# A change to a kernel

A Trainium2 kernel in raw Bass. Each change is traced through the code before it is run; then its result is given, and at the end why.

## The inputs

From the reference program:

~~~python
kernel_name = 'mk_perceiver_d1_seqx_r8_a4fb94'
~~~

The reference program's inputs, by name, type and shape:

~~~text
x: float32 [4, 128, 128]
ctx_1024: float32 [4, 2048, 128]
mask_1x1xSxS2_ff0: float32 [1, 1, 128, 2048]
L0_xattn_Wq: float32 [128, 128]
L0_xattn_bq: float32 [128]
L0_xattn_Wk: float32 [128, 128]
L0_xattn_bk: float32 [128]
L0_xattn_Wv: float32 [128, 128]
L0_xattn_bv: float32 [128]
L0_xattn_Wo: float32 [128, 128]
L0_xattn_bo: float32 [128]
L0_attn_W_in: float32 [128, 128]
L0_attn_W_out: float32 [128, 128]
L0_attn_Wp: float32 [384, 128]
L0_attn_bp: float32 [384]
L0_attn_alpha_log: float32 [128]
L0_attn_delta_bias: float32 [128]
L0_attn_log_gamma: float32 []
L0_ffn_w1: float32 [512, 128]
L0_ffn_b1: float32 [512]
L0_ffn_w2: float32 [128, 512]
L0_ffn_b2: float32 [128]
~~~

## The kernel

This version passes the check below. Parts that the changes do not touch are left out, as marked.

~~~python
import concourse.bass as bass
from concourse import mybir
from contextlib import ExitStack
import math
F32 = mybir.dt.float32
BF16 = mybir.dt.bfloat16
I32 = mybir.dt.int32
ALU = mybir.AluOpType
ACT = mybir.ActivationFunctionType
AX = mybir.AxisListType
P = 128
HEAD_COLS = 9
SQUARINGS = 24
SQ_PERIOD = 4
TINY = 1e-36
# ... lines 16 to 19 left out
def perceiver_block(nc, x, ctx_in, mask, Wq, bq, Wk, bk, Wv, bv, Wo, bo, W_in, W_out, Wp, bp,
                    alpha_log, delta_bias, log_gamma, w1, b1, w2, b2, ident_in, gather_in, head_rows_in, out):
    B, T, D = x.shape
    KEYS = ctx_in.shape[1]
    HEADS = 16
    HD = D // HEADS
    PAIRS = HEADS // 2
    CHUNKS = KEYS // 512
    KT = KEYS // P
    HID = w1.shape[0]
    HB = HID // P
    TOK = B * T
    UNITS = B * PAIRS * CHUNKS
    ALL_PAIRS = B * PAIRS
    ALL_CHUNKS = B * CHUNKS
    EARLY = CHUNKS
    FIRST = 2 * CHUNKS
    CTX_SLOTS = 6
    LEAD = 8
    WARM_UP = 7
# ... lines 40 to 45 stand in the diff
    ROWS = 2 * TRIPLE + HD
    ALL_ROWS = ROWS + PARTS
    HALF_ROWS = 64
    LOADS = 16 * 4
    BK, BQ, BV, ALPHA, DBIAS, BP0, B1_0, VECS = 0, 1, 2, 3, 4, 5, 8, 12
    ctx = ExitStack()
    with ctx:
# ... lines 53 to 58 left out
        ident = sb("ident", [P, P])
        ident_bf = sb("ident_bf", [P, P], BF16)
        gather = sb("gather", [P, 2 * HEAD_COLS])
        ones = sb("ones", [P, P])
        x_sb = sb("x_sb", [P, B, D])
        w_kv = sb("w_kv", [P, 3, D])
        w_nat = sb("w_nat", [P, 6, D])
        w1_nat = sb("w1_nat", [P, HB, D])
        w2_nat = sb("w2_nat", [P, HID])
        kvT = sb("kvT", [P, 3, D])
        wT = sb("wT", [P, 6, D])
        W_IN, W_OUT, W_O, W_P = 0, 1, 2, 3
        w1T = sb("w1T", [P, HB, P])
        w2T = sb("w2T", [P, HB, D])
        vec_nat = sb("vec_nat", [VECS, P])
        vec = sb("vec", [P, VECS])
# ... lines 75 to 88 left out
        q_all = sb("q_all", [P, PAIRS, B, T], BF16)
        ctx_buf = sb("ctx_buf", [P, CTX_SLOTS, 4, D])
        ctxT = sb("ctxT", [P, EARLY, 512])
        k_parts = sb("k_parts", [P, 3, B * KEYS], BF16)
        k_r1 = sb("k_r1", [P, 2, 512])
        k_32 = sb("k_32", [P, 4, 512])
        v_all = sb("v_all", [P, B * KT, HEADS * HEAD_COLS])
        k_rows = sb("k_rows", [P, 4, KEYS], BF16)
        q_max = sb("q_max", [P, 2, T], BF16)
# ... lines 98 to 100 left out
        max_cols = sb("max_cols", [P, 2, P], BF16)
        probs = sb("probs", [P, 4, 2, 512])
        oT_sb = sb("oT_sb", [P, 2, P])
        o_raw = sb("o_raw", [P, PAIRS, 2 * HEAD_COLS])
# ... lines 105 to 110 left out
        gram = sb("gram", [P, 2, P])
        power = sb("power", [P, 2, 2, P])
        sq_junk = sb("sq_junk", [P, 2, P])
        fro = sb("fro", [P, 2])
        fro_inv = sb("fro_inv", [P, 2])
# ... lines 116 to 120 left out
        ps = ctx.enter_context(nc.psum_tensor("ps", [P, 8, 512], F32))
        w_sgn, w_bin = (k_parts[:, a, 0:KEYS].bitcast(F32).rearrange("p (i n) -> p i n", n=P) for a in range(2))
# ... lines 123 to 129 left out
        ld = {n: sem("ld_" + n) for n in ("ident", "x", "x_rest", "wk", "wq", "wv", "vec_qk", "vec", "ssm", "w", "mlp",
# ... lines 131 to 133 left out
        ctxT_ready = sem("ctxT_ready")
        k_done = sem("k_done")
        v_done = sem("v_done")
# ... lines 137 to 141 left out
        sq_done = sem("sq_done")
        pow_ready = sem("pow_ready")
        fro_ready = sem("fro_ready")
        fro_summed = sem("fro_summed")
        fro_inv_ready = sem("fro_inv_ready")
        k_first = [sem(f"k_first{c}") for c in range(CHUNKS)]
# ... lines 148 to 155 left out
        turned = sem("turned")
        q_max_ready = sem("q_max_ready")
        keyscores_ready = sem("keyscores_ready")
        k32_ready = sem("k32_ready")
        v_half_ready = sem("v_half_ready")
# ... lines 161 to 163 left out
        oT_ready = sem("oT_ready")
        o_copied = sem("o_copied")
# ... lines 166 to 168 left out
        def once(name):
            return sems[name] if name in sems else sem(name)
        def wait(eng, s, value):
            if isinstance(value, int) and value <= 0:
                return
            eng.wait_ge(s, value)
# ... lines 175 to 179 left out
        def bank(h, i):
            return ps[:, 4 * h + i, :]
        def cols(h):
            return slice(HALF * h, HALF * h + HALF)
# ... lines 184 to 189 stand in the diff
            eng.dma_start(k_dram[b, :, :, 512 * c:512 * c + 512], k_parts[:, :, 512 * n:512 * n + 512]
                          ).then_inc(k_stored[b % 2] if b else k_first[c], 16)
        def load_half_pair(eng, i, h, keys, loaded):
            b, p = divmod(i, PAIRS)
            at, first = HALF_ROWS * h, 16 * p + HD * h
            n = keys.stop - keys.start
            triples = k_dram[b, first:first + HD, :, keys].rearrange("r i n -> (r i) n")
            eng.dma_start(k_rows[at:at + 2 * TRIPLE, i % 4, keys],
                          triples.unsqueeze(1).broadcast_to((TRIPLE, 2, n))).then_inc(loaded, 16)
            eng.dma_start(k_rows[at + 2 * TRIPLE:at + ROWS, i % 4, keys], k_dram[b, first:first + HD, 0, keys]
                          ).then_inc(loaded, 16)
        all_keys = slice(0, KEYS)
        first_tokens, rest_tokens = slice(0, T), slice(T, TOK)
# ... lines 203 to 210 left out
        def load_q(eng, tok, s):
            batches = slice(tok.start // T, tok.stop // T)
            for h in range(2):
                at = HALF_ROWS * h
                eng.dma_start(q_all[at:at + ROWS, :, batches, :].rearrange("r p b t -> r p (b t)"),
                              q_dram[:, h, 0:ROWS, tok].rearrange("p m t -> m p t")).then_inc(s, 16)
        @block.sync
        def _(sp):
            def load_ctx(n):
                wait(sp, ctx_turned, n - CTX_SLOTS + 1)
# ... lines 221 to 224 left out
            sp.dma_start(w_kv[:, 0, :], Wk).then_inc(ld["wk"], 16)
            for n in range(1, EARLY):
                load_ctx(n)
            sp.dma_start(w_kv[:, 1, :], Wv).then_inc(ld["wv"], 16)
            sp.dma_start(mask_sb[:, :], mask.rearrange("a b q k -> (a b q) k")).then_inc(ld["mask"], 16)
            for n in range(EARLY, CTX_SLOTS):
                load_ctx(n)
            def load_pair(i):
                wait(sp, keyscores_ready, 2 * CHUNKS * (i - 3))
# ... lines 234 to 252 left out
            sp.dma_start(w1_nat[:, :, :], w1.rearrange("(a p) d -> p a d", p=P)).then_inc(ld["mlp"], 16)
            sp.dma_start(w2_nat[:, :], w2).then_inc(ld["mlp"], 16)
            sp.dma_start(w_nat[:, W_IN, :], W_in).then_inc(ld["ssm"], 16)
            sp.dma_start(w_nat[:, W_OUT, :], W_out).then_inc(ld["ssm"], 16)
            store_chunk(EARLY)
            for i in range(4, ALL_PAIRS):
                if i % PAIRS == 0:
                    sp.wait_ge(k_stored[i // PAIRS % 2], 16 * CHUNKS * (2 if i // PAIRS == 3 else 1))
# ... lines 261 to 274 left out
                if i == PAIRS:
                    for v, at in ((bv, BV), (alpha_log, ALPHA), (delta_bias, DBIAS), (bp, BP0), (b1, B1_0)):
                        n = v.shape[0] // P
                        sp.dma_start(vec_nat[at:at + n, :], v.rearrange("(a p) -> a p", p=P)).then_inc(ld["vec"], 16)
                    sp.dma_start(w_nat[:, W_O, :], Wo).then_inc(ld["w"], 16)
                    sp.dma_start(w_nat[:, W_P:W_P + 3, :], Wp.rearrange("(a p) d -> p a d", p=P)).then_inc(ld["w"], 16)
# ... lines 281 to 286 left out
        def _(pe):
# ... lines 288 to 292 left out
            pe.wait_ge(ld["ident"], 16)
            def turn(dst, src):
                return pe.transpose(dst, src, ident[:, :])
            def turn_ctx(bank, n):
                pe.wait_ge(ctx_loaded[n % CTX_SLOTS], 16 * (n // CTX_SLOTS) + 16)
                for j in range(4):
                    t = turn(ps[:, bank, P * j:P * j + P], ctx_buf[:, n % CTX_SLOTS, j, :])
                t.then_inc(ctx_turned, 1)
            def project_k(bank, n):
                pe.wait_ge(ctxT_ready, n + 1)
                pe.matmul(ps[:, bank, :], kvT[:, 0, :], ctxT[:, n % EARLY, :], start=True, stop=True
                          ).then_inc(k_done, 1)
            def project_v(bank, n):
# ... lines 306 to 308 left out
                t.then_inc(v_done, 1)
# ... lines 310 to 314 left out
            pe.wait_ge(ld["wk"], 16)
            turn(ps[:, 2, 0:P], w_kv[:, 0, :])
            pe.wait_ge(ld["vec_qk"], 32)
            pe.transpose(ps[:, 2, 3 * P:3 * P + 2], vec_nat[0:2, :], ident[0:2, 0:2]).then_inc(once("kqv_turned"), 1)
# ... lines 319 to 321 left out
            pe.wait_ge(ld["wq"], 16)
            turn(ps[:, 2, P:2 * P], w_kv[:, 2, :]).then_inc(once("kqv_turned"), 1)
# ... lines 324 to 328 left out
            pe.matmul(ps[:, 2, 0:P], kvT[:, 2, :], xnT[:, 0:T], start=True, stop=True).then_inc(once("q_done"), 1)
# ... lines 330 to 332 left out
            pe.wait_ge(ld["wv"], 16)
            turn(ps[:, 3, P:2 * P], w_kv[:, 1, :]).then_inc(once("kqv_turned"), 1)
# ... lines 335 to 347 left out
            pe.wait_ge(ctxT_ready, 5)
# ... lines 349 to 366 left out
            def scores_allowed(u):
# ... lines 368 to 380 left out
                wait(pe, pmax_ready, u - 1)
# ... lines 382 to 393 left out
            def keyscores(u, h, masked):
                i, c = divmod(u, CHUNKS)
                if c == 0 and h == 0:
                    pe.wait_ge(q_max_ready, i + 1)
                if u < SPARE:
                    wait(pe, probs_ready, 2 * u - 1 + h)
                elif u == SPARE:
                    pe.wait_ge(pmax_ready, UNITS - 1)
                else:
                    pe.wait_ge(probs_ready, 2 * u - 3 + h)
                rows = slice(HALF_ROWS * h, HALF_ROWS * h + ALL_ROWS)
                for j in range(4):
                    dst = ps[:, key_bank(u, h), P * j:P * j + P]
                    if masked:
                        mask_key(dst, c, j, j == 0)
                    at = 512 * c + P * j
                    t = pe.matmul(dst, k_rows[rows, i % 4, at:at + P], q_max[rows, i % 2, :],
                                  start=not masked, stop=True, skip_group_check=masked)
                t.then_inc(keyscores_ready, 1)
            def pv(u):
                i, c = divmod(u, CHUNKS)
                if c == 0:
                    wait(pe, oT_ready, i)
                    if i == 0:
# ... lines 418 to 423 stand in the diff
                    for h in range(2):
                        at = 32 * (2 * (j % 2) + h)
                        t = pe.matmul(ps[at:at + HEAD_COLS, 6, 0:P],
                                      v_all[:, KT * (i // PAIRS) + 4 * c + j, first + HEAD_COLS * h:
                                            first + HEAD_COLS * h + HEAD_COLS],
                                      probs[:, c, h, P * j:P * j + P],
                                      start=(c == 0 and j < 2), stop=(c == CHUNKS - 1 and j >= 2))
                t.then_inc(pv_done, 1)
            def turn_out(i):
                pe.wait_ge(oT_ready, i + 1)
                if i == 0:
                    pe.wait_ge(ld["rows"], 16 * 4)
                return pe.matmul(ps[:, 7, 384:384 + 2 * HEAD_COLS], oT_sb[:, i % 2, :], gather[:, :],
# ... lines 437 to 571 stand in the diff
            def early_k(n):
                pe.wait_ge(k32_ready, n - EARLY)
                project_k(5, n)
            def early_v(n):
                pe.wait_ge(v_ready, n)
                project_v(7, n)
            def attend(masked):
# ... lines 579 to 593 left out
                pe.matmul(ps[:, 6, T:TOK], kvT[:, 2, :], xnT[:, T:TOK], start=True, stop=True
# ... lines 595 to 598 left out
                turn_max(0).then_inc(turned, 1)
                scores(5, masked)
                pe.wait_ge(ctxT_ready, FIRST)
                pe.wait_ge(k32_ready, FIRST - EARLY)
# ... lines 603 to 606 left out
                pe.wait_ge(v_ready, FIRST)
                for g in range(UNITS):
                    i = g // CHUNKS
                    ahead = g + LEAD < UNITS
                    if ahead:
                        scores_allowed(g + LEAD)
                        half_scores(g + LEAD, 1, masked)
                    if g + 1 < UNITS:
                        keyscores(g + 1, 0, masked)
                    if ahead:
# ... lines 617 to 631 stand in the diff
                for b in halves[h]:
                    t = turn(bank(h, TURN)[:, P * (b % 2):P * (b % 2) + P], src[:, b, :])
                t.then_inc(s, 1)
            def by_token(h, at, lhsT, rhs, s):
# ... lines 636 to 639 left out
            def finish():
# ... lines 641 to 643 left out
                for h in range(2):
                    pe.wait_ge(once("oNT_ready"), h + 1)
                    by_token(h, PROJ, xnT, wT[:, W_O, :], once("attn_done"))
# ... lines 647 to 650 left out
                for h in range(2):
                    pe.wait_ge(once("lnT_ready"), h + 1)
                    pe.matmul(bank(h, RAW_DELTA)[:, 0:HALF], wT[:, W_P, :], xnT[:, cols(h)], start=True, stop=True
                              ).then_inc(once("ssm_done"), 1)
                for h in range(2):
                    for i in range(2):
                        t = pe.matmul(bank(h, RAW_BC)[:, HALF * i:HALF * i + HALF], wT[:, W_P + 1 + i, :],
# ... lines 658 to 677 left out
                def mlp_out(h, blocks):
                    for i in blocks:
                        pe.wait_ge(once("gelu_ready"), HB * h + i + 1)
# ... lines 681 to 692 left out
                mlp_out(0, range(2, HB)).then_inc(once("mlp_done"), 1)
                hidden(1)
                mlp_out(1, range(HB)).then_inc(once("mlp_done"), 1)
# ... lines 696 to 705 left out
        def _(act):
            act.dma_start(ident[:, :], ident_in).then_inc(ld["ident"], 16)
            rows = lambda v: v.rearrange("(a p) -> a p", p=P)
            for v, at in ((bk, BK), (bq, BQ)):
                act.dma_start(vec_nat[at:at + 1, :], rows(v)).then_inc(ld["vec_qk"], 16)
            act.dma_start(x_sb[:, 0, :], x[0]).then_inc(ld["x"], 16)
            act.dma_start(w_kv[:, 2, :], Wq).then_inc(ld["wq"], 16)
            act.dma_start(x_sb[:, 1:B, :], x[1:B].rearrange("b t d -> t b d")).then_inc(ld["x_rest"], 16)
            def copy(dst, src, s, n=1):
                act.activation(dst, src, ACT.Copy).then_inc(s, n)
            def copy_ctx(bank, n):
                act.wait_ge(ctx_turned, n + 1)
                copy(ctxT[:, n % EARLY, :], ps[:, bank, :], ctxT_ready)
            def first_k(n):
                act.wait_ge(k_done, n + 1)
                act.activation(k_parts[:, 0, 512 * n:512 * n + 512], ps[:, 4 + n % 2, :], ACT.Identity,
                               bias=vec[:, BK:BK + 1]).then_inc(k1_ready, 1)
            def whole_k(n):
                act.wait_ge(k_done, n + 1)
                act.activation(k_32[:, n % 4, :], ps[:, 5, :], ACT.Identity, bias=vec[:, BK:BK + 1]
                               ).then_inc(k32_ready, 1)
            def v_heads(tile, n):
                return v_all[:, tile:tile + n, :].rearrange("p t (h m) -> p (t h) m", m=HEAD_COLS)[:, :, 0:HD]
            def take_vall(bank, n):
                act.wait_ge(v_done, n + 1)
# ... lines 731 to 756 left out
            copy_ctx(4, 4)
# ... lines 758 to 762 left out
            for n in range(EARLY, FIRST):
                whole_k(n)
                if n + 1 < FIRST:
                    copy_ctx(4, n + 1)
                take_vall(7, n)
                if n == EARLY + 1:
                    act.wait_ge(once("xn_turned"), 2)
                    copy(xnT[:, T:TOK], ps[:, 6, T:TOK], once("qT_ready"))
            def exp_unit(u):
                wait(act, pv_done, u - 3)
                for h in range(2):
                    act.wait_ge(keyscores_ready, 2 * u + h + 1)
                    act.activation(probs[:, u % CHUNKS, h, :], ps[:, key_bank(u, h), :], ACT.Exp).then_inc(probs_ready, 1)
            def copy_out(i):
# ... lines 777 to 801 stand in the diff
                    act.wait_ge(fro_inv_ready, 2 * (k // SQ_PERIOD) + 2)
                    for w in range(2):
                        t = act.activation(power[:, (k + 1) % 2, w, :], ps[:, 7, P * w:P * w + P], ACT.Identity,
                                           scale=fro_inv[:, w:w + 1])
                        if w == 0:
                            t.then_inc(once("pow_half"), 1)
# ... lines 808 to 841 stand in the diff
            act.activation(sv[:, 1:2], sv[:, 0:1], ACT.Exp, scale=-1.0).then_inc(once("alpha_step"), 1)
            for h in range(2):
                act.wait_ge(once("oN_turned"), h + 1)
                act.activation(xnT[:, cols(h)], bank(h, TURN)[:, 0:HALF], ACT.Identity, bias=vec[:, BV:BV + 1]
                               ).then_inc(once("oNT_ready"), 1)
            for h in range(2):
                act.wait_ge(once("ln_turned"), h + 1)
                copy(xnT[:, cols(h)], bank(h, TURN)[:, 0:HALF], once("lnT_ready"))
            act.wait_ge(once("small_ready"), 1)
            for h in range(2):
                act.wait_ge(once("ssm_done"), h + 1)
                act.activation(SP_ABS[:, cols(h)], bank(h, RAW_DELTA)[:, 0:HALF], ACT.Abs, bias=sv[:, 5:6]
# ... lines 854 to 858 left out
            act.activation(sv[:, 2:3], sv[:, 1:2], ACT.Ln, bias=1.0).then_inc(once("alpha_step"), 1)
            for h in range(2):
                act.wait_ge(once("exp_ready"), h + 1)
                act.activation(SP_LN[:, cols(h)], SP_EXP[:, cols(h)], ACT.Ln, bias=1.0).then_inc(once("sp_ln_ready"), 1)
            def gate_tanh(h, i):
                act.wait_ge(once("ssm_done"), 2 + h + 1)
                act.activation((G_B, G_C)[i][:, cols(h)], bank(h, RAW_BC)[:, HALF * i:HALF * i + HALF], ACT.Tanh,
                               bias=vec[:, BP0 + 1 + i:BP0 + 2 + i]).then_inc(once("tanh_ready"), 1)
# ... lines 867 to 892 left out
            for h in range(2):
                act.wait_ge(once("ln_turned"), 2 + h + 1)
                copy(xnT[:, cols(h)], bank(h, TURN)[:, 0:HALF], once("lnT_ready"))
                for i in range(HB):
                    act.wait_ge(once("h_done"), 2 * h + i // 2 + 1)
                    act.activation(probs[:, i, 0, cols(h)], bank(h, HIDDEN + i // 2)[:, HALF * (i % 2):HALF * (i % 2) + HALF],
                                   ACT.Gelu, bias=vec[:, B1_0 + i:B1_0 + i + 1]).then_inc(once("gelu_ready"), 1)
        @block.gpsimd
        def _(gp):
            gp.memset(ones[:, :], 1.0).then_inc(once("ones_ready"), 1)
            gp.memset(neg_half[:, :], -0.5).then_inc(once("ones_ready"), 1)
            gp.memset(sv[:, 9:10], EPS).then_inc(once("pads_ready"), 1)
            def root_inv_halves(norm):
                for h in range(2):
                    two = slice(2 * h, 2 * h + 2)
# ... lines 908 to 910 left out
            gp.memset(q_all[:, :, :, :].rearrange("r p b q -> r (p b q)").bitcast(F32), 0.0
                      ).then_inc(once("q_all_zeroed"), 1)
            gp.memset(v_all[:, :, :].rearrange("p t (h m) -> p (t h) m", m=HEAD_COLS)[:, :, HD:HD + 1], 1.0
                      ).then_inc(once("pads_ready"), 1)
            gp.memset(max_cols[:, :, :], 0.0).then_inc(once("pads_ready"), 1)
# ... lines 916 to 923 left out
            def third(n):
                keys = slice(512 * n, 512 * n + 512)
                gp.wait_ge(k2_ready, n + 1)
                gp.tensor_tensor(k_parts[:, 2, keys], k_r1[:, n % 2, :], k_parts[:, 1, keys], ALU.subtract
                                 ).then_inc(k3_ready, 1)
            def split_k(n, step):
                m = n - EARLY
# ... lines 931 to 937 stand in the diff
                    gp.tensor_tensor(r1, k_all, k_parts[:, 0, keys], ALU.subtract).then_inc(split_k_step, 1)
                elif step == 2:
                    gp.wait_ge(split_k_step, 4 * m + 2)
# ... lines 941 to 946 left out
            w_halves = ((slice(0, HB), w1_nat[:, :, :].rearrange("p a d -> p (a d)")), (slice(HB, 2 * HB), w2_nat[:, :]))
            flat = lambda t, sl: t[:, sl, :].rearrange("p a d -> p (a d)")
            def binarise(c, half):
                sl, nat = w_halves[half]
                step = once("w_bin_step")
                if c == 0:
                    gp.wait_ge(once("w_neg_ready"), 4)
                    gp.tensor_tensor(flat(w_sgn, sl), flat(w_sgn, sl), flat(w_bin, sl), ALU.subtract).then_inc(step, 1)
                elif c == 1:
                    gp.wait_ge(step, half + 1)
                    gp.wait_ge(once("w_abs_ready"), 2)
                    if half == 0:
                        a = w_abs[:, 0:HB].unsqueeze(2).broadcast_to((P, HB, D))
                    else:
                        a = w_abs[:, HB:HB + 1].unsqueeze(2).broadcast_to((P, HB, D))
                    gp.tensor_tensor(w_bin[:, sl, :], w_sgn[:, sl, :], a, ALU.mult).then_inc(step, 1)
                elif c == 2:
                    gp.wait_ge(step, 2 + half + 1)
                    gp.tensor_tensor(flat(w_bin, sl), flat(w_bin, sl), nat, ALU.subtract).then_inc(step, 1)
                else:
                    gp.wait_ge(step, 4 + half + 1)
                    gp.tensor_tensor(flat(w_bin, sl), flat(w_bin, sl), nat, ALU.add).then_inc(once("w_bin_ready"), 1)
# ... lines 969 to 979 left out
            def split_max(i):
# ... lines 981 to 983 left out
                wait(gp, turned, i - 1)
# ... lines 985 to 992 left out
            for i in range(ALL_PAIRS):
                split_max(i)
                if i == 0:
                    spread = lambda v: v.rearrange("(a n) -> a n", a=1).broadcast_to((P, D))
                    gp.dma_start(bo_rows[:, :], spread(bo)).then_inc(ld["rows"], 16)
                    gp.dma_start(b2_rows[:, :], spread(b2)).then_inc(ld["rows"], 16)
                    gp.dma_start(log_gain[:, :], log_gamma.broadcast_to((P, 1))).then_inc(ld["rows"], 16)
                    gp.dma_start(gather[:, :], gather_in).then_inc(ld["rows"], 16)
# ... lines 1001 to 1010 left out
                if 24 <= i < 24 + B:
                    if i == 24:
                        gp.wait_ge(ld["rows"], 16 * 4)
                        gp.wait_ge(ld["x"], 16)
                        gp.wait_ge(ld["x_rest"], 16)
                    gp.tensor_tensor(x_bo[:, i - 24, :], x_sb[:, i - 24, :], bo_rows[:, :], ALU.add
                                     ).then_inc(once("x_bo_ready"), 1)
            gp.wait_ge(once("norm_step"), 2)
# ... lines 1019 to 1026 left out
        def _(dve):
            def moments(batches):
                s = once("xn_step")
                first, n = batches[0], len(batches)
# ... lines 1031 to 1063 left out
            def weight_sums(half):
                if half == 0:
                    dve.wait_ge(ld["mlp"], 32)
# ... lines 1067 to 1071 left out
            def weight_means():
                dve.wait_ge(once("w_abs_step"), 2)
                dve.tensor_scalar(w_abs[:, 0:HB], w_abs[:, 0:HB], 1.0 / D, None, ALU.mult
                                  ).then_inc(once("w_abs_ready"), 1)
                dve.tensor_scalar(w_abs[:, HB:HB + 1], w_abs[:, HB:HB + 1], 1.0 / HID, None, ALU.mult
                                  ).then_inc(once("w_abs_ready"), 1)
            def weight_signs(half, positive):
                nat = w2_nat[:, :] if half else w1_nat[:, :, :].rearrange("p a d -> p (a d)")
                dst = (w_sgn if positive else w_bin)[:, HB * half:HB * half + HB, :].rearrange("p a d -> p (a d)")
                dve.tensor_scalar(dst, nat, 0.0, None, ALU.is_gt if positive else ALU.is_lt
                                  ).then_inc(once("w_neg_ready"), 1)
            def mask_magnitude():
                dve.wait_ge(ld["mask"], 16)
                for half in range(2):
                    dve.tensor_reduce(mask_abs[:, half:half + 1], mask_sb[:, KEYS // 2 * half:KEYS // 2 * (half + 1)],
# ... lines 1087 to 1091 left out
            def rest_k(n):
                keys = slice(512 * n, 512 * n + 512)
                dve.wait_ge(k1_ready, n + 1)
                wait(dve, k3_ready, n - 1)
                dve.scalar_tensor_tensor(k_r1[:, n % 2, :], ps[:, 4 + n % 2, :], vec[:, BK:BK + 1],
                                         k_parts[:, 0, keys], ALU.add, ALU.subtract).then_inc(r1_ready, 1)
                dve.wait_ge(r1_ready, n + 1)
                dve.tensor_copy(k_parts[:, 1, keys], k_r1[:, n % 2, :]).then_inc(k2_ready, 1)
            def sum_squares(slot):
                for w in range(2):
                    dve.tensor_tensor_reduce(sq_junk[:, w, :], power[:, slot, w, :], power[:, slot, w, :],
# ... lines 1103 to 1109 stand in the diff
            moments((0,))
            normalise_x((0,), 0)
            dve.wait_ge(ld["ident"], 16)
            dve.tensor_copy(ident_bf[:, :], ident[:, :]).then_inc(once("ident_bf_ready"), 1)
# ... lines 1114 to 1117 left out
            for n in range(1, EARLY):
                rest_k(n)
            mask_magnitude()
            flag_mask()
# ... lines 1122 to 1128 stand in the diff
                                             ).then_inc(once("ray_ready"), 1)
                dve.wait_ge(once("ray_ready"), 2)
                for w in range(2):
                    dve.tensor_tensor_reduce(sq_junk[:, w, :], power[:, 0, w, :], power[:, 0, w, :],
                                             1.0, 0.0, ALU.mult, ALU.add, ray[:, 2 + w:3 + w]
                                             ).then_inc(once("ray_ready"), 1)
            def norms():
                dve.wait_ge(once("ray_summed"), 1)
                dve.tensor_scalar(ray_all[:, :], ps[:, 7, 0:4], TINY, None, ALU.max).then_inc(once("ray_all_ready"), 1)
                dve.wait_ge(once("ray_all_ready"), 1)
                dve.reciprocal(fro_inv[:, :], ray_all[:, 2:4]).then_inc(once("ray_inv"), 1)
                dve.wait_ge(once("ray_inv"), 1)
                dve.tensor_tensor(norm_inv[:, :], ray_all[:, 0:2], fro_inv[:, :], ALU.mult
                                  ).then_inc(once("norm_step"), 1)
                dve.wait_ge(once("norm_step"), 1)
                dve.tensor_scalar(norm_inv[:, :], norm_inv[:, :], 1.0, None, ALU.max).then_inc(once("norm_step"), 1)
            def max_unit(u):
                i, c = divmod(u, CHUNKS)
                dve.wait_ge(scores_ready, u + 1)
                if c == 0:
                    wait(dve, negmax_ready, i - 1)
# ... lines 1150 to 1152 left out
            def neg_max(i):
                dve.wait_ge(pmax_ready, CHUNKS * i + CHUNKS)
                wait(dve, split_step, 4 * (i - 1))
                dve.tensor_reduce(negmax[:, i % 2, :], pmax[:, i % 2, :, :], AX.X, ALU.max, negate=True
                                  ).then_inc(negmax_ready, 1)
# ... lines 1158 to 1164 stand in the diff
                b, p = divmod(i, PAIRS)
                dve.wait_ge(turned, i + 3)
                if p == 0:
                    wait(dve, o_ready, b)
                dve.tensor_copy(o_raw[:, p, :], ps[:, 7, 384:384 + 2 * HEAD_COLS]).then_inc(o_copied, 1)
            def normalise(b):
                o = o_raw[:, :, :].rearrange("q p (h m) -> q (p h) m", h=2)
                dve.wait_ge(o_copied, PAIRS * b + PAIRS)
                dve.reciprocal(rden[:, :], o[:, :, HD]).then_inc(rden_ready, 1)
                dve.wait_ge(rden_ready, b + 1)
                dve.tensor_tensor(o_nat[:, b, :].rearrange("q (h m) -> q h m", h=HEADS),
                                  o[:, :, 0:HD], rden[:, :].unsqueeze(2).broadcast_to((P, HEADS, HD)), ALU.mult
                                  ).then_inc(o_ready, 1)
            def side(g):
                i = g // CHUNKS
                if g % CHUNKS == 1:
                    if i + 1 < ALL_PAIRS:
                        add_max(i + 1)
                    if i > 0:
# ... lines 1184 to 1205 stand in the diff
                max_unit(u)
                if u == 9:
                    split_q(rest_tokens, 4)
                elif u == 11:
                    split_q_rest(rest_tokens, 4)
                elif u in (42, 44):
                    weight_sums((u - 42) // 2)
                elif u == 46:
                    weight_means()
                elif u in (48, 50, 52, 54):
                    weight_signs((u - 48) // 4, u % 4 == 0)
                if u % CHUNKS == CHUNKS - 1:
                    neg_max(u // CHUNKS)
                if u == CHUNKS - 1:
# ... lines 1220 to 1224 left out
                    side(u - LEAD)
            for g in range(UNITS - LEAD, UNITS):
                side(g)
            copy_out(ALL_PAIRS - 1)
# ... lines 1229 to 1235 stand in the diff
            dve.tensor_tensor(sv[:, 7:8], sv[:, 3:4], norm_inv[:, 0:1], ALU.mult).then_inc(once("gain_ready"), 1)
            def by_half(a, h):
                return a[:, 2 * h:2 * h + 2, :].rearrange("p b d -> p (b d)")
            def add_and_moments(norm, h, add, producer):
# ... lines 1240 to 1357 left out
def kernel(**inputs):
# ... lines 1359 to 1362 left out
    gather = _np.zeros((P, 2 * HEAD_COLS), _np.float32)
# ... lines 1364 to 1381 left out
~~~

## The check

Each version is built for the chip and then run in the instruction-level simulator with its race detector on. The run must end, and the outputs must be finite and agree with the reference within bounds. A version can fail by a data race, a semaphore race, a deadlock, NaN or inf, wrong values, a read of memory that it has not written, or a refusal by the build. The simulator fills memory that was never written with NaN and refuses most reads of bytes that still belong to an earlier tile.

## Change 1, to the kernel above

~~~diff
--- before.py
+++ after.py
@@ -40,6 +40,7 @@
     WARM_LN2, WARM_Y, WARM_Y0 = 8, 11, 12
     SQUARE_UNITS = 64
     RAY_UNITS = SQUARE_UNITS + 2 * SQUARINGS
+    W_SLOTS = tuple(SQUARE_UNITS + at for at in (3, 7, 11, 15, 27, 31, 35, 39))
     assert (T, D, CHUNKS, B, HD) == (128, 128, 4, 4, 8)
     PARTS = 3
     TRIPLE = HD * PARTS
@@ -184,6 +185,10 @@
         SPARE = UNITS - LEAD + 1
         def key_bank(u, h):
             return h if u >= SPARE and u % 2 else 4 + h
+        def max_place(i):
+            return ps[:, 7, 2 * P:3 * P] if i else ps[:, 6, P:2 * P]
+        def w_slots_to(u):
+            return sum(at < u for at in W_SLOTS)
         block = ctx.enter_context(nc.Block())
         def store_k(eng, n):
             b, c = divmod(n, CHUNKS)
@@ -418,6 +423,9 @@
                         pe.wait_ge(v_ready, FIRST)
                     elif i >= 2 * PAIRS:
                         pe.wait_ge(v_half_ready, 2 * CHUNKS * (i // PAIRS - 1))
+                    m = i - SQUARE_UNITS // CHUNKS
+                    if 0 <= m < SQUARINGS // 2 and m % 2 == 0:
+                        pe.wait_ge(fro_inv_ready, m + 1)
                 pe.wait_ge(probs_ready, 2 * u + 2)
                 first = 2 * HEAD_COLS * (i % PAIRS)
                 for j in range(4):
@@ -437,135 +445,104 @@
                                  start=True, stop=True)
             def turn_max(i):
                 pe.wait_ge(split_step, 4 * i + 4)
-                return pe.matmul(ps[:, 7 if i else 6, 128:128 + P], max_cols[:, i % 2, :], ident_bf[:, :], start=True, stop=True)
+                return pe.matmul(max_place(i), max_cols[:, i % 2, :], ident_bf[:, :], start=True, stop=True)
             def side_taken(i):
                 wait(pe, o_copied, i)
                 wait(pe, q_max_ready, min(i + 2, ALL_PAIRS))
             def side_turns(i):
+                if i + 1 < ALL_PAIRS:
+                    t = turn_max(i + 1)
                 if i > 0:
                     t = turn_out(i - 1)
-                if i + 1 < ALL_PAIRS:
-                    t = turn_max(i + 1)
                 t.then_inc(turned, 1)
-            def side_prep(n, at, i):
-                m = n - FIRST
+            def half_v(n, half):
+                for j in range(2):
+                    at = P * (2 * half + j)
+                    pe.matmul(ps[:, 7, P * j:P * j + P], ctxT[:, n % EARLY, at:at + P], kvT[:, 1, :],
+                              start=True, stop=True)
+            def side_prep(u, i):
+                m, at = divmod(u // 2, CHUNKS)
+                n = FIRST + m
                 if at == 0:
-                    wait(pe, v_half_ready, 2 * m)
-                    if n == ALL_CHUNKS - 1:
-                        pe.wait_ge(pow_ready, 1)
-                        pe.wait_ge(once("gram_ready"), 1)
-                    turn_ctx(7, n)
+                    pe.wait_ge(ctxT_ready, n + 1)
+                    half_v(n, 0)
+                    side_turns(i)
                 elif at == 1:
-                    pe.wait_ge(ctxT_ready, n + 1)
+                    pe.wait_ge(v_half_ready, 2 * m + 1)
+                    side_taken(i)
+                    pe.matmul(ps[:, 7, :], kvT[:, 0, :], ctxT[:, n % EARLY, :], start=True, stop=True
+                              ).then_inc(k_done, 1)
+                elif at == 2:
+                    pe.wait_ge(k32_ready, FIRST - EARLY + m + 1)
+                    half_v(n, 1)
                     side_turns(i)
-                elif at in (2, 3):
-                    if at == 2:
-                        side_taken(i)
+                else:
+                    pe.wait_ge(v_half_ready, 2 * m + 2)
+                    side_taken(i)
+                    if n + 1 < ALL_CHUNKS:
+                        turn_ctx(7, n + 1)
                     else:
-                        pe.wait_ge(k32_ready, FIRST - EARLY + 2 * m + 1)
-                    half = slice(256 * (at - 2), 256 * (at - 2) + 256)
-                    pe.matmul(ps[:, 7, half], kvT[:, 0, :], ctxT[:, n % EARLY, half], start=True, stop=True
-                              ).then_inc(k_done, 1)
-                elif at in (4, 6):
-                    if at == 4:
-                        pe.wait_ge(k32_ready, FIRST - EARLY + 2 * m + 2)
-                    else:
-                        side_taken(i)
-                    for j in range(at - 4, at - 2):
-                        t = pe.matmul(ps[:, 7, P * j:P * j + P], ctxT[:, n % EARLY, P * j:P * j + P], kvT[:, 1, :],
-                                      start=True, stop=True)
-                    t.then_inc(v_done, 1)
-                elif at == 5:
-                    pe.wait_ge(v_half_ready, 2 * m + 1)
-                    side_turns(i)
-                elif n == ALL_CHUNKS - 2:
-                    pe.wait_ge(v_half_ready, 2 * m + 2)
-                    pe.wait_ge(ld["ssm"], 32)
-                    for w in range(2):
-                        t = pe.matmul(ps[:, 7, P * w:P * w + P], w_nat[:, w, :], w_nat[:, w, :], start=True, stop=True)
-                    t.then_inc(sq_done, 1)
-                elif n == ALL_CHUNKS - 1:
-                    pe.wait_ge(v_half_ready, 2 * m + 2)
-                    sum_norms(0)
-            def turn_vectors():
-                pe.wait_ge(ld["vec"], 16 * 5)
-                pe.transpose(ps[:, 7, 3 * P:3 * P + VECS], vec_nat[:, :], ident[0:VECS, 0:VECS])
-            def turn_weights(first, n):
-                for i in range(n):
-                    t = turn(ps[:, 7, P * i:P * i + P], w_nat[:, first + i, :])
-                t.then_inc(once("w_turned"), 1)
-            def turn_binary(half):
-                pe.wait_ge(once("w_bin_ready"), 2)
-                for i in range(HB):
-                    t = turn(ps[:, 7, P * i:P * i + P], w_bin[:, HB * half + i, :])
+                        pe.wait_ge(ld["ssm"], 32)
+                        for w in range(2):
+                            t = pe.matmul(ps[:, 7, P * w:P * w + P], w_nat[:, w, :], w_nat[:, w, :],
+                                          start=True, stop=True)
+                        t.then_inc(sq_done, 1)
+            def turn_slot(u):
+                j = W_SLOTS.index(u)
+                if j == 0:
+                    pe.wait_ge(ld["w"], 32)
+                elif j == 4:
+                    pe.wait_ge(once("w_bin_ready"), 2)
+                if j == 3:
+                    pe.wait_ge(ld["vec"], 16 * 5)
+                    t = pe.transpose(ps[:, 7, 3 * P:3 * P + VECS], vec_nat[:, :], ident[0:VECS, 0:VECS])
+                else:
+                    for i in range(2):
+                        src = w_nat[:, 2 * j + i, :] if j < 3 else w_bin[:, 2 * (j - 4) + i, :]
+                        t = turn(ps[:, 7, P * (2 + i):P * (3 + i)], src)
                 t.then_inc(once("w_turned"), 1)
             def sum_norms(norms):
                 pe.wait_ge(once("ones_ready"), 2)
                 pe.wait_ge(fro_ready, 2 * norms + 2)
-                pe.matmul(ps[:, 7, 0:2], ones[:, :], fro[:, :], start=True, stop=True).then_inc(fro_summed, 1)
+                pe.matmul(ps[:, 6, 2 * P:2 * P + 2], ones[:, :], fro[:, :], start=True, stop=True
+                          ).then_inc(fro_summed, 1)
             def square(k):
                 pe.wait_ge(pow_ready, k + 1)
                 for w in range(2):
                     t = pe.matmul(ps[:, 7, P * w:P * w + P], power[:, k % 2, w, :], power[:, k % 2, w, :],
                                   start=True, stop=True)
                 t.then_inc(sq_done, 1)
-            def side_squares(g, i):
-                m, at = divmod(g - SQUARE_UNITS, 8)
-                k = SQ_PERIOD * m
-                if at == 0:
-                    pe.wait_ge(fro_inv_ready, 2 * m + 1)
-                    square(k)
-                elif at == 1:
-                    pe.wait_ge(pow_ready, k + 2)
+            def side_squares(u, i):
+                k = (u - SQUARE_UNITS) // 2
+                wait(pe, once("wT_ready"), w_slots_to(u))
+                if k == 0:
+                    pe.wait_ge(once("gram_ready"), 1)
+                if k % 2 == 1:
+                    side_taken(i)
+                square(k)
+                if k % SQ_PERIOD == 0:
+                    pe.wait_ge(oT_ready, i)
+                    sum_norms(k // SQ_PERIOD)
+                if k % 2 == 0:
                     side_turns(i)
-                elif at == 2:
-                    side_taken(i)
-                    square(k + 1)
-                elif at == 3:
-                    square(k + 2)
-                elif at == 4:
-                    square(k + 3)
-                elif at == 5:
-                    pe.wait_ge(pow_ready, k + 5)
-                    side_turns(i)
-                elif at == 6 and m in (0, 1, 3, 4):
-                    side_taken(i)
-                    if m == 0:
-                        pe.wait_ge(ld["w"], 32)
-                        turn_weights(0, 4)
-                    elif m == 1:
-                        turn_vectors()
-                        turn_weights(4, 2)
-                    else:
-                        turn_binary(m - 3)
-                elif at == 7 and k + SQ_PERIOD < SQUARINGS:
-                    if m < 2:
-                        pe.wait_ge(once("wT_ready"), m + 1)
-                    elif m > 2:
-                        pe.wait_ge(once("wT_ready"), m)
-                    else:
-                        side_taken(i)
-                    sum_norms(m + 1)
-            def side_last(g, i):
-                at = g - RAY_UNITS
-                if at == 0:
-                    side_taken(i - 1)
+                elif u in W_SLOTS:
+                    turn_slot(u)
+            def side_last(u, i):
+                at = u - RAY_UNITS
+                if at == 1:
                     pe.wait_ge(pow_ready, SQUARINGS + 1)
                     for w in range(2):
-                        t = pe.matmul(ps[:, 7, P * w:P * w + P], gram[:, w, :], power[:, 0, w, :],
-                                      start=True, stop=True)
-                    t.then_inc(once("ray_done"), 1)
-                elif at % CHUNKS == 1:
-                    if at == 1:
-                        pe.wait_ge(once("ray_ready"), 4)
-                    else:
-                        side_taken(i - 1)
-                        pe.wait_ge(once("norm_step"), 1 if at > 5 else 0)
+                        pe.matmul(ps[:, 7, P * w:P * w + P], gram[:, w, :], power[:, 0, w, :], start=True, stop=True)
                     side_turns(i)
-                elif at == 6:
+                elif at == 3:
                     side_taken(i)
+                    pe.wait_ge(once("ray_ready"), 4)
                     pe.matmul(ps[:, 7, 0:4], ones[:, :], ray[:, :], start=True, stop=True
                               ).then_inc(once("ray_summed"), 1)
+                elif at % CHUNKS == 1:
+                    side_taken(i - 1)
+                    pe.wait_ge(once("norm_step"), 1)
+                    side_turns(i)
             def early_turn(n):
                 pe.wait_ge(ctxT_ready, n)
                 turn_ctx(4, n)
@@ -617,15 +594,20 @@
                         half_scores(g + LEAD, 0, masked).then_inc(scores_ready, 1)
                     if g + 1 < UNITS:
                         keyscores(g + 1, 1, masked)
-                    pv(g)
                     if g == 0:
+                        turn_ctx(7, FIRST)
                         pe.wait_ge(q_max_ready, 1)
-                    if g < SQUARE_UNITS:
-                        side_prep(FIRST + g // 8, g % 8, i)
+                    elif g % 2 == 0:
+                        pv(g - 2)
+                        pv(g - 1)
+                    elif g < SQUARE_UNITS:
+                        side_prep(g, i)
                     elif g < RAY_UNITS:
                         side_squares(g, i)
                     else:
                         side_last(g, i)
+                pv(UNITS - 2)
+                pv(UNITS - 1)
                 side_taken(ALL_PAIRS - 1)
                 turn_out(ALL_PAIRS - 1).then_inc(turned, 1)
             def turn_half(h, src, s):
@@ -777,25 +759,25 @@
                 act.wait_ge(pv_done, CHUNKS * i + CHUNKS)
                 wait(act, turned, i + 1)
                 copy(oT_sb[:, i % 2, :], ps[:, 6, 0:P], oT_ready)
-            def side_prep(n, at):
-                m = n - FIRST
-                if at == 0:
-                    act.wait_ge(v_done, FIRST + 2 * m)
-                    copy_ctx(7, n)
-                elif at in (2, 3):
-                    act.wait_ge(k_done, FIRST + 2 * m + at - 1)
+            def half_v(n, half, i):
+                act.wait_ge(turned, i + 2)
+                copy(v_heads(4 * n + 2 * half, 2), ps[:, 7, 0:2 * P].rearrange("p (t m) -> p t m", m=HD), v_half_ready)
+            def side_prep(u):
+                m, at = divmod(u // 2, CHUNKS)
+                n = FIRST + m
+                if at in (0, 2):
+                    half_v(n, at // 2, u // CHUNKS)
+                elif at == 1:
+                    act.wait_ge(k_done, n + 1)
                     act.wait_ge(split_k_step, 4 * (m + 1))
-                    half = slice(256 * (at - 2), 256 * (at - 2) + 256)
-                    act.activation(k_32[:, n % 4, half], ps[:, 7, half], ACT.Identity, bias=vec[:, BK:BK + 1]
+                    act.activation(k_32[:, n % 4, :], ps[:, 7, :], ACT.Identity, bias=vec[:, BK:BK + 1]
                                    ).then_inc(k32_ready, 1)
-                elif at == 7 and n == ALL_CHUNKS - 2:
+                elif n + 1 < ALL_CHUNKS:
+                    copy_ctx(7, n + 1)
+                else:
                     act.wait_ge(sq_done, 1)
                     for dst, s in ((gram[:, :, :], once("gram_ready")), (power[:, 0, :, :], pow_ready)):
                         copy(dst.rearrange("p w d -> p (w d)"), ps[:, 7, 0:2 * P], s)
-                elif at in (4, 6):
-                    act.wait_ge(v_done, FIRST + 2 * m + (at - 2) // 2)
-                    copy(v_heads(4 * n + at - 4, 2),
-                         ps[:, 7, P * (at - 4):P * (at - 2)].rearrange("p (t m) -> p t m", m=HD), v_half_ready)
             def take_square(k):
                 act.wait_ge(sq_done, k + 2)
                 if k % SQ_PERIOD == 0:
@@ -808,34 +790,35 @@
                     t.then_inc(pow_ready, 1)
                 else:
                     copy(power[:, (k + 1) % 2, :, :].rearrange("p w d -> p (w d)"), ps[:, 7, 0:2 * P], pow_ready)
-            def side_squares(g):
-                m, at = divmod(g - SQUARE_UNITS, 8)
-                if at in (0, 2, 3, 4):
-                    take_square(SQ_PERIOD * m + (0, 0, 1, 2, 3)[at])
-                elif at == 6 and m == 0:
-                    act.wait_ge(once("w_turned"), 1)
-                    copy(wT[:, 0:4, :].rearrange("p a d -> p (a d)"), ps[:, 7, :], once("wT_ready"))
-                elif at == 6 and m == 1:
-                    act.wait_ge(once("w_turned"), 2)
-                    copy(wT[:, 4:6, :].rearrange("p a d -> p (a d)"), ps[:, 7, 0:2 * P], once("vec_ready"))
+            def take_weights(j):
+                if j == 3:
                     copy(vec[:, 2:VECS], ps[:, 7, 3 * P + 2:3 * P + VECS], once("wT_ready"))
-                elif at == 6 and m == 3:
-                    act.wait_ge(once("w_turned"), 3)
-                    copy(w1T[:, :, :].rearrange("p a d -> p (a d)"), ps[:, 7, :], once("wT_ready"))
-                elif at == 6 and m == 4:
-                    act.wait_ge(once("w_turned"), 4)
-                    copy(w2T[:, :, :].rearrange("p a d -> p (a d)"), ps[:, 7, :], once("wT_ready"))
+                else:
+                    dst = (wT if j < 3 else w1T if j < 6 else w2T)[:, 2 * (j if j < 3 else j % 2):, :]
+                    copy(dst[:, 0:2, :].rearrange("p a d -> p (a d)"), ps[:, 7, 2 * P:4 * P], once("wT_ready"))
+            def side_squares(u):
+                k = (u - SQUARE_UNITS) // 2
+                if k % 2 == 0:
+                    act.wait_ge(turned, u // CHUNKS + 2)
+                elif u in W_SLOTS:
+                    act.wait_ge(once("w_turned"), W_SLOTS.index(u) + 1)
+                take_square(k)
+                if u in W_SLOTS:
+                    take_weights(W_SLOTS.index(u))
             for g in range(UNITS):
                 exp_unit(g)
                 if g == 8:
                     act.wait_ge(ld["rows"], 16 * 4)
                     act.activation(sv[:, 3:4], log_gain[:, :], ACT.Exp).then_inc(once("alpha_step"), 1)
-                if g > 0 and g % CHUNKS == 0:
+                if g == 1:
+                    copy_ctx(7, FIRST)
+                elif g % CHUNKS == 1:
                     copy_out(g // CHUNKS - 1)
-                if 0 < g <= SQUARE_UNITS:
-                    side_prep(FIRST + (g - 1) // 8, (g - 1) % 8)
-                elif SQUARE_UNITS < g <= RAY_UNITS:
-                    side_squares(g - 1)
+                elif g > 0 and g % 2 == 0:
+                    if g <= SQUARE_UNITS:
+                        side_prep(g - 1)
+                    elif g <= RAY_UNITS:
+                        side_squares(g - 1)
             copy_out(ALL_PAIRS - 1)
             act.activation(sv[:, 0:1], vec[:, ALPHA:ALPHA + 1], ACT.Abs).then_inc(once("alpha_step"), 1)
             act.wait_ge(once("alpha_step"), 2)
@@ -931,7 +914,7 @@
                 keys = slice(512 * n, 512 * n + 512)
                 k_all, r1 = k_32[:, n % 4, :], k_r1[:, n % 2, :]
                 if step == 0:
-                    gp.wait_ge(k32_ready, m + 1 if n < FIRST else FIRST - EARLY + 2 * (n - FIRST) + 2)
+                    gp.wait_ge(k32_ready, m + 1)
                     gp.tensor_copy(k_parts[:, 0, keys], k_all).then_inc(split_k_step, 1)
                 elif step == 1:
                     gp.wait_ge(split_k_step, 4 * m + 1)
@@ -1103,7 +1086,7 @@
                                              1.0, 0.0, ALU.mult, ALU.add, fro[:, w:w + 1]).then_inc(fro_ready, 1)
             def invert_norms(norms):
                 dve.wait_ge(fro_summed, norms + 1)
-                dve.tensor_scalar(fro_inv[:, :], ps[:, 7, 0:2], TINY, None, ALU.max).then_inc(fro_inv_ready, 1)
+                dve.tensor_scalar(fro_inv[:, :], ps[:, 6, 2 * P:2 * P + 2], TINY, None, ALU.max).then_inc(fro_inv_ready, 1)
                 dve.wait_ge(fro_inv_ready, 2 * norms + 1)
                 dve.reciprocal(fro_inv[:, :], fro_inv[:, :]).then_inc(fro_inv_ready, 1)
             dve.wait_ge(ld["x"], 16)
@@ -1122,7 +1105,7 @@
             dve.wait_ge(ld["x_rest"], 16)
             moments((1, 2, 3))
             def rayleigh():
-                dve.wait_ge(once("ray_done"), 1)
+                dve.wait_ge(turned, RAY_UNITS // CHUNKS + 2)
                 for w in range(2):
                     dve.tensor_tensor_reduce(sq_junk[:, w, :], ps[:, 7, P * w:P * w + P], power[:, 0, w, :],
                                              1.0, 0.0, ALU.mult, ALU.add, ray[:, w:w + 1]
@@ -1158,7 +1141,7 @@
             def add_max(i):
                 dve.wait_ge(turned, i + 1)
                 wait(dve, keyscores_ready, 2 * CHUNKS * (i - 1))
-                dve.tensor_tensor(q_max[:, i % 2, :], ps[:, 7 if i else 6, 128:128 + P], q_all[:, i % PAIRS, i // PAIRS, :],
+                dve.tensor_tensor(q_max[:, i % 2, :], max_place(i), q_all[:, i % PAIRS, i // PAIRS, :],
                                   ALU.add
                                   ).then_inc(q_max_ready, 1)
             def copy_out(i):
@@ -1184,22 +1167,16 @@
                         copy_out(i - 1)
                         if i % PAIRS == 0:
                             normalise(i // PAIRS - 1)
-                at = g - SQUARE_UNITS
-                m = at // 8
-                if g == SQUARE_UNITS - 4:
-                    dve.wait_ge(pow_ready, 1)
-                    sum_squares(0)
-                elif g == SQUARE_UNITS - 1:
-                    invert_norms(0)
-                elif 0 <= at and m < SQUARINGS // SQ_PERIOD - 1:
-                    if at % 8 == 5:
-                        dve.wait_ge(pow_ready, SQ_PERIOD * (m + 1) + 1)
+                m, at = divmod(g - SQUARE_UNITS + 1, 2 * SQ_PERIOD)
+                if 0 <= m < SQUARINGS // SQ_PERIOD:
+                    if at == 0:
+                        dve.wait_ge(pow_ready, SQ_PERIOD * m + 1)
                         sum_squares(0)
-                    elif at % 8 == 7:
-                        invert_norms(m + 1)
-                elif g == RAY_UNITS:
+                    elif at == 1:
+                        invert_norms(m)
+                elif g == RAY_UNITS + 2:
                     rayleigh()
-                elif g == RAY_UNITS + 6:
+                elif g == RAY_UNITS + 4:
                     norms()
             normalise_x((1, 2, 3), 1)
             for u in range(UNITS):
@@ -1229,7 +1206,7 @@
             normalise(B - 1)
             dve.memset(q_r1[:, :].rearrange("p (b t) -> p b t", b=B)[:, :, 0:1], 0.0
                        ).then_inc(once("first_step_ready"), 1)
-            dve.wait_ge(once("wT_ready"), 2)
+            dve.wait_ge(once("wT_ready"), 4)
             dve.tensor_tensor(sv[:, 5:6], vec[:, BP0:BP0 + 1], vec[:, DBIAS:DBIAS + 1], ALU.add
                               ).then_inc(once("small_ready"), 1)
             dve.wait_ge(once("norm_ready"), 1)
~~~

### Trace

**Step 1. Hunks.**
- Constants: `W_SLOTS` = units 67, 71, 75, 79, 91, 95, 99, 103.
- Helpers: `max_place` (bank 6 cols 128:256 for pair 0, else bank 7 cols 256:384) and `w_slots_to`.
- `pv`: adds a `fro_inv_ready` wait at even m.
- PE side work: `half_v`, `side_prep`, `turn_slot`, `sum_norms` (now bank 6 cols 256:258), `side_squares`, `side_last`.
- PE main loop: `pv` in pairs at even g, side work at odd g, two `pv` after the loop.
- ACT: `half_v`, `side_prep`, `take_weights`, `side_squares`, loop.
- GpSimd: the `k32_ready` count.
- DVE: `invert_norms` address, `rayleigh` wait, `add_max` place, `side` schedule, `wT_ready` 4.

**Step 2. Can delayed `pv` deadlock with `exp_unit`?** UNITS = 4·8·4 = 128. `exp_unit(u)` waits `pv_done` u-3. At PE iteration g, `keyscores(g+1)` waits at most for exp(g), so at most `pv_done` g-3 is needed. For even g, iteration g-2 issued pv up to g-3, a count of g-2. For odd g the count is g-1. At g=126, pv(124) and pv(125) go out; the two calls after the loop give 128. `wait(act, pv_done, u - 3)` can always be met.

**Step 3. `copy_out` on ACT.** It runs at g=4i+5 and waits `pv_done` 4i+4, which pv(4i+3) at PE g=4i+4 supplies. `turned` i+1 comes from `side_turns(i-1)`, whose final count is i+1. pv(4i) at g=4i+2 waits `oT_ready` i, supplied at ACT g=4i+1, whose exp needs keyscores issued at PE 4i and `pv_done` 4i-2, supplied by pv(4i-3) at PE g=4i-2. No cycle.

**Step 4. Prep, first chunk.** g=0: `turn_ctx(7, FIRST)` follows the printed `pe.wait_ge(v_ready, FIRST)`, so bank 7 is free. ACT g=1 copies it, making `ctxT_ready` 9. u=1: PE waits 9, writes cols 0:256, then `turn_max(1)` into 256:384; `turned` becomes 2. ACT g=2 waits `turned` 0+2. u=3: `v_half_ready` 1 and `side_taken(0)` (`q_max_ready` 2) precede the full-bank K matmul, `k_done` 9; ACT waits n+1 = 9. u=5: `k32_ready` 5, second half, `side_turns(1)`, `turned` 3. u=7: `v_half_ready` 2, `side_taken(1)`, then chunk 9 is turned. Each PE write of bank 7 has waits on both ACT and DVE readers.

**Step 5. Counts.** K now increments once per chunk, so `gp.wait_ge(k32_ready, m + 1)` with m=4 asks 5, which matches. `k_32` slot n%4 is protected by `split_k_step` 4(m+1). `pv` at i=16 needs `v_half_ready` 8, and halves still increment twice per chunk. The V view is 32×8 on both sides.

**Step 6. Middle and last prep.** At u=63, m=7, at=3, n+1=16, so the gram matmuls run; ACT g=64 makes `gram_ready` and `pow_ready` 1. DVE side(63) waits `pow_ready` 1; ACT's exp(64) depends on keyscores(64), issued before PE's side work at 63, and `q_max_ready` 17 comes from side(61). The chain moves forward.

**Step 7. Is DVE's `invert_norms` one unit early a deadlock?** side(64) waits `fro_summed` 1, issued by PE at u=65. Before that PE needs `pmax_ready` 72 for scores(73); DVE has already run max_unit(72), giving 73. `oT_ready` 16 comes from ACT g=65, needing pv(63) from PE g=64. It repeats at 72/73 with pmax 80. On the printed waits it closes; lines 368-380 are partly unseen.

**Step 8. Does `sum_norms` in bank 6 destroy `pv` accumulation?** The Trainium skill says a first matmul clears written bits over the whole bank on its quadrants. It runs at u=65, 73, …, 105. By then pv has finished units to 63, 71, …, 103, all pair ends, and `pe.wait_ge(oT_ready, i)` shows they were read. The next pv starts with `start=(c == 0 and j < 2)` over all four quadrants. The DVE read of bank 6 against the next PE write: i=16 waits `fro_inv_ready` 1, i=18 waits 3, i=26 waits 11, each being the first increment of that inversion.

**Step 9. Squares and weights.** k=0 at u=65, k=1 at 67, k=23 at 111. Slots all lie at u≡3 mod 4, so k is odd and `side_taken(i)` precedes. ACT waits `w_turned` before reading the square; the next PE trip waits `wT_ready`. Slots 0-2 fill `wT` 0..5, slot 3 `vec`, 4-5 `w1T`, 6-7 `w2T`, with sources `w_bin` 0..7. DVE's `wT_ready` 4 is the vector copy. `w_bin_ready` is awaited at u=91; the GpSimd placement of `binarise` is left out. Power slot 0, read by DVE at `pow_ready` 4m+1, is rewritten by take_square(4m+1), after ACT passed `fro_inv_ready` 2m+2.

**Step 10. Tail.** `pow_ready` reaches 25 at ACT g=112; u=113 multiplies gram by slot 0. `turned` 30 equals `side_turns(28)`, so `rayleigh` reads finished data. u=115 waits `side_taken(28)` and `ray_ready` 4. u=117 waits `norm_step` 1 before overwriting bank 7. u=125 has only `turn_out(30)`. The final `turn_out(31)` makes `turned` 34, which `copy_out(31)` needs. `pmax_ready` 127 for unit 121 follows side(117), met at u=117.

**Step 11. Can ACT and DVE meet in bank 7?** After `turned` i+2, ACT reads cols 0:256 (`half_v` or a square) while `add_max` and `copy_out` read 256:402. Nothing orders these two. The Trainium skill says even two reads by different engines on one bank and quadrant collide on silicon. Both are reads of disjoint columns, so no data hazard exists between them; whether the check counts a read-read pair is not shown. Every pair with a PE write is ordered.

**Step 12. Weighing.** No count, cycle or accumulation fault was found. The one open place is step 11, possible only if read against read counts as a conflict. The riskiest new write is `sum_norms` into bank 6, closed by `pe.wait_ge(oT_ready, i)` before it and `pe.wait_ge(fro_inv_ready, m + 1)` after it. The forecast is a pass, with a bank conflict as the leading alternative.

Verdict before the run: it passes the check (chance of passing: 75 in 100).

### Result

The version failed with a data race.

~~~text
PsumBankConflict: PSUM bank conflict (core 0): DVE READ(ps) and the earlier Activation READ(ps) both use PSUM bank 7, partitions 0-31, and nothing orders them: the earlier instruction is Activation instruction #49 and engine DVE is only synchronized with Activation instructions through #46.
Prior Instruction I-8871 : ACT Activation wait:S[turned]>=2 out=[dt.float32@v_all_set+4608:[[9216, 128], [9, 32], [1, 8]]] in=[dt.float32@ps_set+3584:[[4096, 128], [1, 256]], 0, 1, 0] func=ActivationFunctionType.Copy  update:S[v_half_ready]++1
Current Instruction I-10402 : DVE TensorTensor wait:S[turned]>=2 out=[dt.bfloat16@q_max_set+128:[[256, 128], [1, 128]]] in=[dt.float32@ps_set+3840:[[4096, 128], [1, 128]], dt.bfloat16@q_all_set+512:[[4096, 128], [1, 128]]] op=AluOpType.add  update:S[q_max_ready]++1
~~~

## Trying a fix

Step 11 found it: the Activation read at `ps_set+3584` and the DVE `add_max(1)` read at `ps_set+3840` share bank 7 and wait only for `turned` 2. The repair here is to order `half_v`, the even squares and both DVE reads; ACT waits for `q_max_ready` and `o_copied`.

~~~diff
--- before.py
+++ after.py
@@ -762,4 +762,6 @@
             def half_v(n, half, i):
                 act.wait_ge(turned, i + 2)
+                act.wait_ge(q_max_ready, i + 2)
+                wait(act, o_copied, i)
                 copy(v_heads(4 * n + 2 * half, 2), ps[:, 7, 0:2 * P].rearrange("p (t m) -> p t m", m=HD), v_half_ready)
             def side_prep(u):
@@ -801,4 +803,6 @@
                 if k % 2 == 0:
                     act.wait_ge(turned, u // CHUNKS + 2)
+                    act.wait_ge(q_max_ready, u // CHUNKS + 2)
+                    act.wait_ge(o_copied, u // CHUNKS)
                 elif u in W_SLOTS:
                     act.wait_ge(once("w_turned"), W_SLOTS.index(u) + 1)
~~~

At pair i, `add_max(i + 1)` gives `q_max_ready` i+2 and `copy_out(i - 1)` gives `o_copied` i, so ACT reads bank 7 after both. DVE's next bank 7 read follows PE writes that wait for ACT. The new risk is a cycle, but `side(4i + 1)` needs only PE work already issued, and `invert_norms` runs one unit earlier. Counts stop at pair 27. A later fault in left-out lines remains possible; a pass is likelier. Chance of passing: 79 in 100.

The patched version passed the check.

The pass confirms that ordering ACT's `half_v` and even squares after both DVE reads clears the conflict and builds no cycle; the patched version was not run on a chip. It cures the fault and gives up the overlap of these reads. Neither hunk was tested alone. The forecast's "needs only PE work already issued" is false: `copy_out` also has `wait(dve, o_ready, b)`, which DVE's own `normalise` meets.

## Why change 1 failed

The deciding rule is in the message and the Trainium skill's PSUM page: two engines in one bank and quadrant at once collide, reads against reads included.

Before the change, the turned maxima had their own trip, and `side_taken(i)` preceded the next matmuls that ACT would read.

A chip would be harmed when the reads overlap in time: error 1004 and mostly wrong data in the colliding reads. No chip run is shown.

The trace in hindsight. Step 11 went wrong in its judgement, not in its finding. It stated "Nothing orders these two" and then dismissed the pair because "Both are reads of disjoint columns, so no data hazard exists". That is false: the PSUM page it cited says colliding reads mostly return wrong data, at disjoint columns too. It also left open whether the check counts read against read; the check's printed wording does not say, and the message shows that it does.

Step 12 therefore forecast a pass although it knew of an unordered pair in one bank and quadrant. The deciding recounts of steps 2, 8 and 10 hold: `pv_done` ends at 128, `turned` at 34, and the bank 6 protection of `sum_norms` closes. The patched version leaves all of these as they were and passed.

To carry over. When a change puts results for two reading engines into one PSUM bank and quadrant, check that the two readers are ordered with each other; disjoint columns and read-only access do not make them safe in a shared bank and quadrant.
